# A change to a kernel

A Trainium2 kernel in raw Bass. Each change is traced through the code before it is run; then its result is given, and at the end why.

## The inputs

The reference program's inputs, by name, type and shape:

~~~text
x: float32 [512, 512]
src: int32 [16896]
dst: int32 [16896]
edge_type_2: int32 [16896]
L0_gnn_Wq: float32 [512, 512]
L0_gnn_bq: float32 [512]
L0_gnn_Wk: float32 [512, 512]
L0_gnn_bk: float32 [512]
L0_gnn_Wv: float32 [512, 512]
L0_gnn_bv: float32 [512]
L0_gnn_Wo: float32 [512, 512]
L0_gnn_bo: float32 [512]
L0_gnn_W1: float32 [512, 1024]
L0_gnn_b1: float32 [1024]
L0_gnn_W2: float32 [1024, 512]
L0_gnn_b2: float32 [512]
L0_gnn_g1: float32 [512]
L0_gnn_be1: float32 [512]
L0_gnn_g2: float32 [512]
L0_gnn_be2: float32 [512]
L1_gnn_lin_W: float32 [512, 512]
L1_gnn_lin_b: float32 [512]
L1_gnn_lin_a: float32 [512]
L1_gnn_conv_W1: float32 [2, 512, 512]
L1_gnn_conv_b1: float32 [2, 512]
L1_gnn_conv_a: float32 [2]
L1_gnn_conv_W2: float32 [2, 512, 512]
L1_gnn_conv_b2: float32 [2, 512]
L1_gnn_bn_gamma: float32 [2, 512]
L1_gnn_bn_beta: float32 [2, 512]
L2_gnn_W: float32 [512, 512]
L2_gnn_b: float32 [512]
L3_gnn_basis1: float32 [30, 512, 512]
L3_gnn_att1: float32 [2, 30]
L3_gnn_gate_w1: float32 [2, 512, 1]
L3_gnn_root1: float32 [512, 512]
L3_gnn_bias1: float32 [512]
L3_gnn_basis2: float32 [30, 512, 512]
L3_gnn_att2: float32 [2, 30]
L3_gnn_gate_w2: float32 [2, 512, 1]
L3_gnn_root2: float32 [512, 512]
L3_gnn_bias2: float32 [512]
~~~

## The kernel

This version passes the check below. Parts that the changes do not touch are left out, as marked.

~~~python
from contextlib import ExitStack
import concourse.bass as bass
import numpy as np
from concourse import mybir
F32 = mybir.dt.float32
F32R = mybir.dt.float32r
BF16 = mybir.dt.bfloat16
F16 = mybir.dt.float16
I32 = mybir.dt.int32
ALU = mybir.AluOpType
ACT = mybir.ActivationFunctionType
P = 128
N = 512
D = 512
C = D // P
HEADS = 8
HD = D // HEADS
# ... lines 18 to 34 left out
RELS = 2
KB = C * BASES
Q = RELS * C
COLT = 4
UNITS = P // COLT
# ... lines 40 to 44 left out
STEP_UNITS = 3
LATE = 1
ATTENTION_BATCHES = (EARLY_UNITS + GAP_UNITS + 2 * C * STEP_UNITS) // BATCH
WEIGHTS = ("q", "k", "v", "o", "f1a", "f1b", "f2a", "f2b", "lin",
           "c1_0", "c2_0", "c1_1", "c2_1", "gcn", "root1", "root2")
PLACE = {"q": 0, "k": 1, "v": 2, "o": 3, "f1a": "hT", "f1b": "landing", "f2a": "hT", "f2b": 0, "lin": 1,
         "c1_0": "landing", "c2_0": "hT", "c1_1": "landing", "c2_1": "hT", "gcn": "landing", "root1": 2,
# ... lines 52 to 58 stand in the diff
             "c2_0": ("ff2_psum", C), "c1_1": ("weight_parts", 4 * C),
             "c2_1": ("weight_parts", 5 * C), "gcn": ("weight_parts", 6 * C),
             "root1": ("c2_1_psum", C), "root2": ("c2_1_psum", C)}
T_ORDER = ("h1T", "hT2", "agg0", "agg1", "agg2")
ROWS = ("bv", "bo", "g1", "be1", "b2", "g2", "be2", "lin_b", "lin_a", "gcn_b", "bias1", "bias2")
RSLOTS = 5
COLS = {}
for _name, _n in (("bq", C), ("bk", C), ("b1", 2 * C), ("c1b", 2 * C), ("c2b", 2 * C), ("gam", 2 * C),
                  ("bet", 2 * C), ("gw1", RELS * C), ("gw2", RELS * C)):
    COLS[_name] = sum(n for _, n in COLS.values()), _n
NCOLS = sum(n for _, n in COLS.values())
def build(nc, x, src, dst, etype, weights, rows, cols, alphas, att, basis, scratch, out):
    with ExitStack() as ctx:
# ... lines 72 to 74 left out
        def sem(name):
            if name not in names:
                names[name] = ctx.enter_context(nc.semaphore(name))
            return names[name]
        bank = [ctx.enter_context(nc.psum_tensor(f"bank{i}", [P, N], F32)) for i in range(4)]
        sbank = ctx.enter_context(nc.psum_tensor("sbank", [P, HEADS, N // 2], F32))
        bank += [sbank[:, 2 * i:2 * i + 2, :].rearrange("p a n -> p (a n)") for i in range(4)]
        def places(*uses):
            made = []
            for use in uses[:-1]:
                with ExitStack() as early:
                    made += [early.enter_context(nc.sbuf_tensor(*t)) for t in use]
            return made + [ctx.enter_context(nc.sbuf_tensor(*t)) for t in uses[-1]]
        xr = sb("xr", [P, C, D])
        hr = sb("hr", [P, C, D])
        hT = sb("hT", [P, C, D])
        qkw, hT_hi, hT_lo = places(
            [("qkw", [P, 2 * C, D], F32)], [("hT_hi", [P, C, D], F32R), ("hT_lo", [P, C, D], F32R)])
        no_edge, row_sum, sum_tmp, adj, adjT_r = places(
            [("no_edge", [P, C, N], BF16), ("row_sum", [P, 2, N // 2], F32), ("sum_tmp", [P, 2, N // 2], F32)],
# ... lines 95 to 125 stand in the diff
        colsb = sb("colsb", [P, NCOLS])
        alph = sb("alph", [P, 2])
        ident = sb("ident", [P, P])
        never = sb("never", [P, P], BF16)
        bq8 = sb("bq8", [P, C])
        stat = sb("stat", [P, 8, C, 12])
        gcn_s = sb("gcn_s", [P, C, 8])
        gate = sb("gate", [P, 2, C, RELS])
# ... lines 134 to 139 left out
        hot_s = cnt[:, :, :, :].rearrange("p r c n -> p (r c n)").bitcast(BF16).rearrange("p (r n) -> p r n", r=HOT)
        hot_d = adjT[:, 0:2, :].rearrange("p a n -> p (a n)").bitcast(BF16).rearrange("p (r n) -> p r n", r=HOT)
        packed = adjT[:, 3, :].bitcast(I32)
        digits = s01[:, :, :].bitcast(I32)
# ... lines 144 to 146 left out
        def row(name):
            return rring[:, ROWS.index(name) % RSLOTS, :]
        def weight(name):
            slot = PLACE[name]
            if slot in ("hT", "landing"):
                return (hT if slot == "hT" else landing)[:, :, :]
            return (wring01, wring23)[slot // 2][:, slot % 2, :, :]
# ... lines 154 to 159 stand in the diff
            eng.wait_ge(sem(f"row_slot{i % RSLOTS}_loaded"), 16 * (i // RSLOTS + 1))
        def need_weight(eng, name):
            place = [w for w in WEIGHTS if PLACE[w] == PLACE[name]]
            eng.wait_ge(sem(f"weight_{PLACE[name]}_loaded"), 16 * (place.index(name) + 1))
        def unit_bank(b):
            return bank[6 if b == 0 else 2 + b % 2 if b < ATTENTION_BATCHES + LATE else 6 + (b + LATE) % 2]
        def place_of(h):
            return 4 * (h // 4) + 2 * (h % 2) + h % 4 // 2
        def probs_of(it):
            return s01[:, (it % 2) * C:(it % 2 + 1) * C, :].rearrange("p c (a n) -> p (c a) n", a=2)
        def st(use, c, a, b=None):
            return stat[:, use, c, a:(a + 1 if b is None else b)]
        def norms(use, c):
            return 2 * C + 2 * c + use - 1 if use in (2, 3) else use * C + c + 1
        def blk(t, c):
            return slice(c * t, (c + 1) * t)
        with nc.Block() as block:
            @block.sync
            def _(sp):
                for i, e in enumerate((src, dst, etype)):
                    sp.dma_start(edge_i[:, i, :], e).then_inc(sem("edges_loaded"), 16)
# ... lines 181 to 185 left out
                for layer in range(2):
                    for c in range(C):
                        for r in range(RELS):
                            q = r * C + c
                            sp.dma_start(attw[c * BASES:(c + 1) * BASES, layer, 0, q:q + 1],
                                         att[layer, r, :].rearrange("(b a) -> b a", a=1)).then_inc(
                                             sem("att_loaded"), 16)
                for n in range(2 * UNITS + BATCH):
# ... lines 194 to 200 left out
                    if n % BATCH == BATCH - 1 and n >= 2 * BATCH - 1:
# ... lines 202 to 204 left out
                        for j in range(COLT):
                            at = j * UNITS + g * BATCH
                            sp.dma_start(scratch[layer, at:at + BATCH, :, :].rearrange("g q o -> (g q) o"),
                                         stage[32 * j:32 * j + 32, b % SLOTS, :]).then_inc(
                                             sem(f"w_stored{b % SLOTS}"), 16)
                for c in range(C):
                    sp.wait_ge(sem("rel1_out_sum"), c + 1)
                    sp.dma_start(out[:, c, :], hr[:, c, :]).then_inc(sem("out_stored"), 16)
                sp.wait_ge(sem("out_stored"), 16 * C)
            @block.gpsimd
            def _(pool):
                pool.memset(attw[:, :, :, :], 0.0).then_inc(sem("att_zero"), 1)
# ... lines 217 to 224 left out
                for i in range(4):
                    pool.dma_start(weight(WEIGHTS[i]), weights[i]).then_inc(sem(f"weight_{i}_loaded"), 16)
                pool.wait_ge(sem("att_loaded"), 16 * 2 * Q)
                for g in range(1, BATCH):
                    pool.tensor_copy(attw[0:KB, :, g, blk(Q, g)], attw[0:KB, :, 0, 0:Q]).then_inc(
# ... lines 230 to 233 left out
                def load_weight(name):
# ... lines 235 to 237 left out
                    pool.dma_start(weight(name), weights[i]).then_inc(sem(f"weight_{PLACE[name]}_loaded"), 16)
# ... lines 239 to 243 left out
                def load_w(layer):
                    for slot in range(SLOTS):
                        pool.wait_ge(sem(f"w_stored{slot}"), stored(slot, (layer + 1) * BATCHES))
                    if layer:
                        pool.wait_ge(sem("w_lo"), RELS)
# ... lines 249 to 269 left out
            def _(act):
                def root(use, c):
# ... lines 272 to 278 left out
                def turn(done, dest, c, base=4):
                    act.wait_ge(sem(done + "_psum"), c + 1)
                    act.copy(dest[:, :, blk(P, c)],
                             bank[base + c % 2][:, :].rearrange("p (f n) -> p f n", f=C)).then_inc(
                                 sem("T_hi" if done in T_ORDER else done), 1)
                def split_weight(name):
                    need_weight(act, name)
                    act.wait_ge(sem(PARTS[name][1]), PARTS[name][2])
                    if name == "c1_0":
                        act.wait_ge(sem("weight_parts"), 3 * C)
                    for k in range(C):
                        act.copy(weight_parts(name)[0][:, k, :], weight(name)[:, k, :]).then_inc(
                            sem("weight_hi"), 1)
                def take(done, dest, c, bias=0.0, func=ACT.Identity, b=None):
                    act.wait_ge(sem(done + "_psum"), c + 1)
# ... lines 294 to 296 left out
                def stage_units(n):
                    for u in (next(unit) for _ in range(n)):
# ... lines 299 to 304 left out
                        act.copy(stage[:, b % SLOTS, :], unit_bank(b)[:, :]).then_inc(
# ... lines 306 to 333 left out
                for n in range(ECH):
                    if on_act(n):
# ... lines 336 to 341 left out
                        act.activation(hot_d[:, n % HOT, :], distance[:, i % 2, :], ACT.Relu,
                                       scale=minus_w[:, n:n + 1], bias=weight_f[:, n:n + 1]).then_inc(
# ... lines 344 to 358 left out
                def invert(it):
# ... lines 360 to 362 left out
                    act.activation(row_sum[:, 1, :], row_sum[:, 1, :], ACT.Exp, scale=-1.0).then_inc(
                        sem("row_inverse"), 1)
                def take_scores(it):
                    act.wait_ge(sem("scores_psum"), 4 * it + 2)
                    act.copy(softmax_tmp[:, :, :], sbank[:, 0:4, :]).then_inc(sem("scores"), 1)
# ... lines 368 to 410 left out
                def batch_norm(l, c):
                    act.wait_ge(sem(f"bnb{l}"), c + 1)
                    act.activation(s1[:, c, :], s1[:, c, :], ACT.Relu, scale=st(4 + l, c, 10),
                                   bias=st(4 + l, c, 11)).then_inc(sem(f"bn{l}"), 1)
                def x3_hi(c):
                    act.wait_ge(sem("x3_psum"), c + 1)
                    act.copy(x_hi[:, :, blk(P, c)],
                             bank[4 + c % 2][:, :].rearrange("p (f n) -> p f n", f=C)).then_inc(sem("x3_hi"), 1)
                for c in range(C):
# ... lines 420 to 422 left out
                    act.copy(hT_hi[:, c, :], bank[C + c][:, :]).then_inc(sem("T_hi"), 1)
                split_weight("c2_0")
                for l in range(2):
# ... lines 426 to 429 left out
                    split_weight("gcn" if l else "c1_1")
                    take(f"c2_{l}", s1[:, 0, :], 0, col("c2b", l * C))
                    take(f"c2_{l}", s1[:, 1, :], 1, col("c2b", l * C + 1))
                    root(4 + l, 0)
                    root(4 + l, 1)
                    take(f"c2_{l}", s1[:, 2, :], 2, col("c2b", l * C + 2))
                    batch_norm(l, 0)
                    root(4 + l, 2)
                    batch_norm(l, 1)
                    take(f"c2_{l}", s1[:, 3, :], 3, col("c2b", l * C + 3))
                    if l == 0:
                        batch_norm(0, 2)
                        root(4, 3)
# ... lines 443 to 452 left out
                        split_weight("c2_1")
                        stage_units(2)
                    else:
                        batch_norm(1, 2)
                        root(5, 3)
# ... lines 458 to 462 left out
                root(6, 0)
                for c in range(C):
                    if c + 1 < C:
                        root(6, c + 1)
                    act.wait_ge(sem("gcn_nb"), c + 1)
                    act.activation(hr[:, c, :], xr[:, c, :], ACT.Relu, scale=gcn_s[:, c, 3:4],
                                   bias=gcn_s[:, c, 4:5]).then_inc(sem("h_gcn"), 1)
                    act.wait_ge(sem("h_gcn"), c + 1)
                    act.copy(x_hi[:, c, :], hr[:, c, :]).then_inc(sem("h_gcn_hi"), 1)
                    if c == 0:
# ... lines 473 to 500 stand in the diff
                                   bias=st(7, c, 10)).then_inc(sem("h_rel0"), 1)
# ... lines 502 to 538 stand in the diff
                def step(ins):
                    steps[0] += 1
                    ins.then_inc(sem("dve_step"), 1)
                    return steps[0]
                def after(n):
                    dve.wait_ge(sem("dve_step"), n)
                dve.wait_ge(sem("edges_loaded"), 48)
                dve.tensor_copy(src_f, edge_i[:, 0, :]).then_inc(sem("edge_step"), 1)
                dve.tensor_scalar(dst_part[:, 0, :], edge_i[:, 1, :], P - 1, None, ALU.bitwise_and).then_inc(
                    sem("edge_step"), 1)
                dve.tensor_scalar(dst_part[:, 1, :], edge_i[:, 1, :], P.bit_length() - 1, None,
                                  ALU.logical_shift_right).then_inc(sem("edge_step"), 1)
                dve.tensor_scalar(rel1, edge_i[:, 2, :], 0.0, None, ALU.not_equal).then_inc(sem("edge_step"), 1)
                dve.wait_ge(sem("edge_step"), 4)
                dve.tensor_copy(dst_lo, dst_part[:, 0, :]).then_inc(sem("edge_step"), 1)
                dve.scalar_tensor_tensor(field, rel1, float(C), dst_part[:, 1, :], ALU.mult, ALU.add).then_inc(
                    sem("edge_step"), 1)
                dve.wait_ge(sem("edge_step"), 6)
                dve.tensor_scalar(edge_w[:, :], field, -FBITS * 2.0 ** 23, 127 * 2.0 ** 23, ALU.mult,
# ... lines 558 to 579 left out
                def take_v(c):
# ... lines 581 to 583 left out
                    dve.tensor_tensor(vr[:, c, :], bank[c][:, :], row("bv"), ALU.add).then_inc(sem("v"), 1)
# ... lines 585 to 593 left out
                def plus_bo(c):
# ... lines 595 to 597 left out
                    dve.tensor_tensor(hr[:, c, :], hr[:, c, :], row("bo"), ALU.add).then_inc(sem("h_plus_bo"), 1)
# ... lines 599 to 629 left out
                NH = N // 2
# ... lines 631 to 645 left out
                with dve.If(fits < 1):
# ... lines 647 to 649 left out
                    dve.tensor_copy(dst_f, edge_i[:, 1, :]).then_inc(sem("slow_step"), 1)
                    for r in range(RELS):
# ... lines 652 to 661 left out
                        for c in range(C):
                            dve.tensor_copy(cnt[:, r, c, :], bank[c][:, :]).then_inc(sem("slow_copied"), 1)
                    dve.wait_ge(sem("slow_copied"), RELS * C)
                    for c in range(C):
                        find_no_edge(cnt[:, 0, c, :], cnt[:, 1, c, :], c, "slow_step")
                    dve.wait_ge(sem("slow_counted"), RELS + 4)
                    dve.tensor_copy(tmp[:, :, :], sbank[:, 0:4, :]).then_inc(sem("slow_step"), 1)
                    dve.wait_ge(sem("slow_step"), 1 + RELS + C + 1)
                    dve.tensor_tensor(tmp[:, :, :], tmp[:, :, :], sbank[:, 4:8, :], ALU.max).then_inc(
                        sem("slow_step"), 1)
                    dve.wait_ge(sem("slow_step"), 1 + RELS + C + 2)
                    dve.tensor_tensor(tmp[:, 0:2, :], tmp[:, 0:2, :], tmp[:, 2:4, :], ALU.max).then_inc(
                        sem("slow_step"), 1)
                    dve.wait_ge(sem("slow_step"), 1 + RELS + C + 3)
                    dve.tensor_tensor(tmp[:, 0, :], tmp[:, 0, :], tmp[:, 1, :], ALU.max).then_inc(
                        sem("slow_step"), 1)
                    dve.wait_ge(sem("slow_step"), 1 + RELS + C + 4)
                def split_weight(name, ks=range(C)):
                    hi, lo = weight_parts(name)
                    i = IN_PARTS.index(name)
                    for k in ks:
                        dve.wait_ge(sem("weight_hi"), i * C + k + 1)
                        dve.tensor_tensor(lo[:, k, :], weight(name)[:, k, :], hi[:, k, :].bitcast(F32),
                                          ALU.subtract).then_inc(sem("weight_parts"), 1)
                def T_lo(done, c, base=4):
                    dve.wait_ge(sem("T_hi"), T_ORDER.index(done) * C + c + 1)
                    if done in ("h1T", "hT2"):
                        dve.tensor_tensor(hT_lo[:, :, blk(P, c)],
                                          bank[base + c % 2][:, :].rearrange("p (f n) -> p f n", f=C),
                                          hT_hi[:, :, blk(P, c)].bitcast(F32), ALU.subtract).then_inc(sem(done), 1)
                    else:
                        at = C + c if done == "agg0" else c
                        dve.tensor_tensor(hT_lo[:, c, :], bank[at][:, :], hT_hi[:, c, :].bitcast(F32),
                                          ALU.subtract).then_inc(sem(done), 1)
                def centre(it):
# ... lines 697 to 699 left out
                    for half in range(2):
                        heads = slice(4 * half, 4 * half + 4)
                        dve.tensor_tensor(sc[:, heads, :], sbank[:, heads, :],
                                          tmp[:, 0:1, :].to_broadcast([P, 4, NH]), ALU.subtract).then_inc(
# ... lines 704 to 751 left out
                for c in range(C):
                    dve.wait_ge(sem("h1T_psum"), c + 1)
                    dve.tensor_tensor(vr[:, c, :], vr[:, c, :], row("b2"), ALU.add).then_inc(sem("h1_plus_b2"), 1)
# ... lines 755 to 758 left out
                dve.wait_ge(sem("adjT"), C)
                for c in range(C):
                    dve.tensor_copy(adjT_r[:, c, :], adjT[:, c, :]).then_inc(sem("adjT_r"), 1)
                def split(x, c, done):
                    after(step(dve.tensor_copy(x_hi[:, c, :], x[:, c, :])))
                    dve.tensor_tensor(x_lo[:, c, :], x[:, c, :], x_hi[:, c, :].bitcast(F32),
                                      ALU.subtract).then_inc(sem(done), 1)
# ... lines 766 to 794 left out
                split_weight("c2_0")
# ... lines 796 to 803 left out
                def x3_lo(c):
                    dve.wait_ge(sem("x3_hi"), c + 1)
                    dve.tensor_tensor(x_lo[:, :, blk(P, c)], bank[4 + c % 2][:, :].rearrange("p (f n) -> p f n", f=C),
                                      x_hi[:, :, blk(P, c)].bitcast(F32), ALU.subtract).then_inc(sem("x3"), 1)
                for l in range(2):
                    for c in range(C):
                        dve.wait_ge(sem(f"c1_{l}_sum"), c + 1)
                        after(step(dve.tensor_scalar(vr[:, c, :], s0[:, c, :], 0.0, alph[:, l:l + 1], ALU.min,
                                                     ALU.mult)))
                        after(step(dve.scalar_tensor_tensor(vr[:, c, :], s0[:, c, :], 0.0, vr[:, c, :], ALU.max,
                                                            ALU.add)))
                        split(vr, c, f"c1_{l}")
# ... lines 816 to 823 left out
                    if l == 0:
                        x3_lo(1)
                        split_weight("c1_1", (0, 1))
                        x3_lo(2)
                        T_lo("agg1", 0)
                        split_weight("c1_1", (2,))
                        x3_lo(3)
                        split_weight("c1_1", (3,))
                        for c in range(1, C):
                            T_lo("agg1", c)
                        split_weight("c2_1")
                for c in range(C + 2):
                    if c < C:
                        dve.wait_ge(sem("x4_psum"), c + 1)
                        dve.tensor_tensor(xr[:, c, :], xr[:, c, :], bank[c][:, :], ALU.add).then_inc(
                            sem("x5"), 1)
                        dve.wait_ge(sem("x5"), c + 1)
                        norm_stats(6, xr[:, c, :], c)
                    if 1 <= c <= C:
                        dve.wait_ge(sem("dinv"), 1)
                        dve.wait_ge(sem("rstd"), norms(6, c - 1))
                        scale, bias = gcn_s[:, c - 1, 3:4], gcn_s[:, c - 1, 4:5]
                        after(step(dve.tensor_scalar(scale, st(6, c - 1, 9), gcn_s[:, c - 1, 2:3], None, ALU.mult)))
                        dve.tensor_scalar(bias, st(6, c - 1, 6), scale, -1.0, ALU.mult, ALU.mult).then_inc(
                            sem("gcn_nb"), 1)
                    if c >= 2:
                        dve.wait_ge(sem("h_gcn_hi"), c - 1)
                        dve.tensor_tensor(x_lo[:, c - 2, :], hr[:, c - 2, :], x_hi[:, c - 2, :].bitcast(F32),
                                          ALU.subtract).then_inc(sem("h_gcn_parts"), 1)
                need_row(dve, "gcn_b")
# ... lines 854 to 859 stand in the diff
                                                        ALU.mult, ALU.add)))
                    after(step(dve.scalar_tensor_tensor(s1[:, c, :], s0[:, c, :], 0.01, s0[:, c, :], ALU.mult,
                                                        ALU.max)))
                    dve.wait_ge(sem("h_gcn"), c + 1)
                    dve.tensor_tensor(xr[:, c, :], xr[:, c, :], s1[:, c, :], ALU.add).then_inc(sem("x6"), 1)
                    dve.wait_ge(sem("x6"), c + 1)
# ... lines 866 to 919 stand in the diff
                    dve.tensor_tensor(hr[:, c, :], bank[c][:, :], xr[:, c, :], ALU.add).then_inc(
                        sem("rel1_out_sum"), 1)
            @block.tensor
            def _(pe):
                def turn(src, c, ready, done, free=None, base=4):
                    pe.wait_ge(sem(ready), c + 1)
                    if c >= 2:
                        pe.wait_ge(sem(done), c - 1)
                    elif free:
                        pe.wait_ge(sem(free), C)
                    for f in range(C):
                        mm = pe.transpose(bank[base + c % 2][:, blk(P, f)], src[:, c, blk(P, f)], ident[:, :])
                    mm.then_inc(sem(done + "_psum"), 1)
                unit = iter(range(2 * UNITS))
                def units(n):
                    for u in (next(unit) for _ in range(n)):
# ... lines 936 to 941 left out
                        for j in range(COLT):
                            mm = pe.matmul(unit_bank(b)[32 * j:32 * j + 32, :], attw[0:KB, u // UNITS, g, :],
                                           bring[0:KB, u % BATCH, j, :], start=(g == 0), stop=(g == BATCH - 1),
                                           tile_position=(0, 32 * j), skip_group_check=True)
                        mm.then_inc(sem("basis_used"), 1)
# ... lines 947 to 949 left out
                def parts_tile(a, b, c, k, t_major):
                    for i, j in ((0, 0), (0, 1), (1, 0)):
                        lhs, rhs = (b[j], a[i]) if t_major else (a[i], b[j])
                        mm = pe.matmul(bank[c][:, :], lhs[:, k, blk(P, c)], rhs[:, k, :],
                                       start=(k == 0 and i == j), stop=(k == C - 1 and i == 1))
                    return mm
                def need_parts(wname):
                    pe.wait_ge(sem("weight_parts"), (IN_PARTS.index(wname) + 1) * C)
                def parts_stage(wname, x, ready, done, order=None, t_major=True):
                    need_parts(wname)
                    seen = 0
                    for c, k in order or IN_PAIRS:
                        need = max(k, c) + 1
                        if ready and need > seen:
                            pe.wait_ge(sem(ready), need)
                            seen = need
                        mm = parts_tile(x, weight_parts(wname), c, k, t_major)
                        if k == C - 1:
                            mm.then_inc(sem(done), 1)
                hT_parts, x_parts = (hT_hi, hT_lo), (x_hi, x_lo)
                def aggregate(ready, done, order=IN_PAIRS, cs=range(C), first_bank=0):
                    def both(dt, counts):
                        seen = 0
                        for c, k in order:
                            if c not in cs:
                                continue
                            need = (k if order is ALL_BANKS else max(k, c)) + 1
                            if ready and need > seen:
                                seen = need
                                pe.wait_ge(sem(ready), seen)
                            for i, x in enumerate((x_hi, x_lo)):
                                mm = pe.matmul(bank[first_bank + c][:, :], x[:, k, blk(P, c)].bitcast(dt), counts[:, k, :],
                                               start=(k == 0 and i == 0), stop=(k == C - 1 and i == 1))
                            if k == C - 1:
                                mm.then_inc(sem(done), 1)
# ... lines 985 to 994 left out
                def qkv_tile(t):
# ... lines 996 to 1001 left out
                    for k in range(C):
                        a, b = ((w[:, k, blk(P, c)], hT[:, k, :]) if which < 2 else
                                (hT[:, k, blk(P, c)], w[:, k, :]))
                        mm = pe.matmul(bank[c][:, :], a, b, start=(k == 0), stop=(k == C - 1))
                    mm.then_inc(sem("qkv"[which] + "_psum"), 1)
# ... lines 1007 to 1018 left out
                NH = N // 2
# ... lines 1020 to 1040 left out
                def attend(it):
# ... lines 1042 to 1046 left out
                    for h in range(HEADS):
                        at = HD * (h % 2)
                        mm = pe.matmul(bank[h // 4][at:at + HD, blk(NH, h // 2 % 2)], vr[:, m, blk(HD, h)],
# ... lines 1050 to 1052 left out
                    mm.then_inc(sem("pv_used"), 1)
# ... lines 1054 to 1067 left out
                with pe.If(fits < 1):
# ... lines 1069 to 1071 left out
                    for r in range(RELS):
                        if r:
                            pe.wait_ge(sem("slow_copied"), C)
                        for c in range(C):
                            mm = pe.matmul(bank[c][:, :], zeros[:, 0:P], zeros[:, :], start=True, stop=False)
                        mm.then_inc(sem("slow_used"), 1)
                        with pe.Fori(0, ECH) as n:
                            pe.wait_ge(sem("slow_hot"), n * 2 + (2 * ECH * r + 2))
                            for c in range(C):
                                mm = pe.matmul(bank[c][:, :], slow_d[:, blk(P, c)], slow_s, start=False, stop=False)
                            mm.then_inc(sem("slow_used"), 1)
                        for c in range(C):
                            mm = pe.matmul(bank[c][:, :], zeros[:, 0:P], zeros[:, :], start=False, stop=True)
                        mm.then_inc(sem("slow_counted"), 1)
                    pe.wait_ge(sem("slow_step"), 1 + RELS + C)
# ... lines 1087 to 1090 left out
                def project(c):
# ... lines 1092 to 1096 left out
                    for k in range(C):
                        mm = pe.matmul(bank[C + c][:, :], qT[:, k, blk(P, c)], weight("o")[:, k, :], start=(k == 0),
                                       stop=(k == C - 1))
                    mm.then_inc(sem("o_psum"), 1)
# ... lines 1101 to 1129 left out
                for c in range(C):
                    if c == C - 1:
                        turn(hr, 0, "h2", "hT2", "adjT")
                        turn(hr, 1, "h2", "hT2", "adjT")
                    for k in range(2 * C):
                        pe.wait_ge(sem("ff1"), max(k + 1, C + c + 1))
                        mm = pe.matmul(bank[c][:, :], s01[:, k, blk(P, c)], (w_a if k < C else w_b)[:, k % C, :],
                                       start=(k == 0), stop=(k == 2 * C - 1))
                    mm.then_inc(sem("ff2_psum"), 1)
                need_parts("lin")
                def lin_tile(c):
                    pe.wait_ge(sem("hT2"), c + 1)
                    pe.wait_ge(sem("x1"), c + 1)
                    for k in range(C):
                        mm = parts_tile(hT_parts, weight_parts("lin"), c, k, False)
                    mm.then_inc(sem("lin_psum"), 1)
                lin_tile(0)
                turn(hr, 2, "h2", "hT2")
                lin_tile(1)
                turn(hr, 3, "h2", "hT2")
# ... lines 1150 to 1157 left out
                parts_stage("c2_0", x_parts, "c1_0", "c2_0_psum")
                def aggregate_column(c):
                    pe.wait_ge(sem("x3"), c + 1)
                    aggregate(None, "agg1_psum", order=BY_TILE, cs=(c,))
                turn(s1, 0, "bn0", "x3", "hT2")
                turn(s1, 1, "bn0", "x3", "hT2")
                units(2)
                aggregate_column(0)
                turn(s1, 2, "bn0", "x3")
                aggregate_column(1)
                turn(s1, 3, "bn0", "x3")
# ... lines 1169 to 1171 left out
                parts_stage("c1_1", hT_parts, "agg1", "c1_1_psum")
                parts_stage("c2_1", x_parts, "c1_1", "c2_1_psum")
                units(2)
                pe.wait_ge(sem("c2_1"), C)
                for f in range(C):
                    pe.wait_ge(sem("bn1"), f + 1)
                    for c in range(C):
                        mm = pe.transpose(bank[c][:, blk(P, f)], s1[:, f, blk(P, c)], ident[:, :])
                        if f == C - 1:
                            mm.then_inc(sem("x4_psum"), 1)
                units(4)
                pe.wait_ge(sem("x5"), C)
                aggregate("h_gcn_parts", "agg2_psum", order=ALL_BANKS)
                units(2)
                parts_stage("gcn", hT_parts, "agg2", "gcn_psum", t_major=False)
                def gates(layer, c):
                    pe.wait_ge(sem(f"relT{layer}"), c + 1)
                    for k in range(C):
# ... lines 1190 to 1261 stand in the diff
    import concourse.bacc as bacc
    from concourse.bass_utils import run_bass_kernel_spmd
    i = {k: np.asarray(v) for k, v in inputs.items()}
    edge = {k: np.ascontiguousarray(i[k].reshape(ECH, P).T) for k in ("src", "dst", "edge_type_2")}
    w1, w2 = i["L0_gnn_W1"], i["L0_gnn_W2"]
    conv1, conv2 = i["L1_gnn_conv_W1"], i["L1_gnn_conv_W2"]
    weights = np.stack([_chunked(w) for w in (
        i["L0_gnn_Wq"], i["L0_gnn_Wk"], i["L0_gnn_Wv"], i["L0_gnn_Wo"], w1[:, :D], w1[:, D:], w2[:D], w2[D:],
# ... lines 1270 to 1274 left out
    cols = np.concatenate([i[k].reshape(-1, P).T for k in (
        "L0_gnn_bq", "L0_gnn_bk", "L0_gnn_b1", "L1_gnn_conv_b1", "L1_gnn_conv_b2", "L1_gnn_bn_gamma",
        "L1_gnn_bn_beta")] + [
            i[k][:, :, 0].reshape(RELS, C, P).transpose(2, 1, 0).reshape(P, -1)
            for k in ("L3_gnn_gate_w1", "L3_gnn_gate_w2")], axis=1)
    basis = np.concatenate([
        i[k].reshape(BASES, C, COLT, UNITS, D).transpose(3, 1, 0, 2, 4).reshape(UNITS, KB, COLT, D)
# ... lines 1282 to 1290 left out
    scratch = nc.dram_tensor("w_scratch", (2, P, Q, D), F32, kind="Internal").ap()
    out = nc.dram_tensor("out_0", (P, C, D), F32, kind="ExternalOutput").ap()
    build(nc, *args, scratch, out)
    r = run_bass_kernel_spmd(nc, [{f"in_{k}": a for k, a in arrays.items()}], core_ids=[0])
    return np.ascontiguousarray(r.results[0]["out_0"].transpose(1, 0, 2)).reshape(N, D)
~~~

## The check

Each version is built for the chip and then run in the instruction-level simulator with its race detector on. The run must end, and the outputs must be finite and agree with the reference within bounds. A version can fail by a data race, a semaphore race, a deadlock, NaN or inf, wrong values, a read of memory that it has not written, or a refusal by the build. The simulator fills memory that was never written with NaN and refuses most reads of bytes that still belong to an earlier tile.

## Change 1, to the kernel above

~~~diff
--- before.py
+++ after.py
@@ -52,7 +52,7 @@
          "root2": 3}
 PARTS = {"f1a": (0, "k_psum", C), "f1b": (1, "o_psum", C), "lin": (1, "ff1_psum", 2 * C),
          "c1_0": (0, "ff2_psum", C), "c2_0": (1, "lin_psum", C), "c1_1": (0, "c1_0_psum", C),
-         "c2_1": (1, "c2_0_psum", C), "gcn": (0, "c1_1_psum", C)}
+         "c2_1": (1, "c2_0_psum", C), "gcn": (0, "c1_1_psum", C), "root1": (None, "agg2_psum", C), "root2": (None, "root_psum", C)}
 IN_PARTS = tuple(PARTS)
 LAST_READ = {"f1a": ("v_psum", C), "f1b": ("v_psum", C), "f2a": ("weight_parts", C),
              "c1_0": ("weight_parts", 2 * C), "f2b": ("ff1_psum", C), "lin": ("ff1_psum", C),
@@ -95,31 +95,32 @@
             [("adj", [P, C, N], F32)], [("adjT_r", [P, C, N], F32R)])
         qT, kT = qkw[:, 0:C, :], qkw[:, C:2 * C, :]
         cnt = sb("cnt", [P, 2, C, N])
-        vr, adjT, G0_hi, G0_lo = places(
+        vr, adjT, xT_hi, xT_lo = places(
             [("vr", [P, C, D], F32), ("adjT", [P, C, N], F32)],
-            [("G0_hi", [P, C, D], F32R), ("G0_lo", [P, C, D], F32R)])
-        s01, gated0_hi, gated0_lo = places(
+            [("xT_hi", [P, C, D], F32R), ("xT_lo", [P, C, D], F32R)])
+        s01, y0_hi, y0_lo = places(
             [("s01", [P, 2 * C, D], F32)],
-            [("gated0_hi", [P, C, D], F32R), ("gated0_lo", [P, C, D], F32R)])
+            [("y0_hi", [P, C, D], F32R), ("y0_lo", [P, C, D], F32R)])
         s0, s1 = s01[:, 0:C, :], s01[:, C:2 * C, :]
         bring, w_hi, w_lo = places(
             [("bring", [P, BATCH, COLT, D], F32)],
             [("w_hi", [P, 2 * C, D], F32R), ("w_lo", [P, 2 * C, D], F32R)])
-        stage, attw, _, landing, G1_hi, G1_lo = places(
+        stage, attw, _, landing, y1_hi, y1_lo = places(
             [("stage", [P, SLOTS, D], F32), ("attw", [P, 2, BATCH, 32], F32),
              ("unused2", [P, D - 2 * BATCH * 32], F32), ("landing", [P, C, D], F32)],
-            [("G1_hi", [P, C, D], F32R), ("G1_lo", [P, C, D], F32R)])
+            [("y1_hi", [P, C, D], F32R), ("y1_lo", [P, C, D], F32R)])
         wring01, w0_hi, w0_lo = places(
             [("wring01", [P, 2, C, D], F32)], [("w0_hi", [P, C, D], F32R), ("w0_lo", [P, C, D], F32R)])
         wring23, w1_hi, w1_lo = places(
             [("wring23", [P, 2, C, D], F32)], [("w1_hi", [P, C, D], F32R), ("w1_lo", [P, C, D], F32R)])
         cnt_r = (w0_hi, w0_lo)
-        softmax_tmp, edge_i, dst_part, edge_f, edge_w, _, gated1_hi, gated1_lo = places(
+        softmax_tmp, edge_i, dst_part, edge_f, edge_w, _, root_hi, root_lo = places(
             [("softmax_tmp", [P, C, N // 2], F32), ("edge_i", [P, 3, ECH], I32),
              ("dst_part", [P, 2, ECH], I32), ("edge_f", [P, 5, ECH], F32), ("edge_w", [P, ECH], I32),
              ("unused", [P, 2 * C * D - C * N // 2 - 11 * ECH], F32)],
-            [("gated1_hi", [P, C, D], F32R), ("gated1_lo", [P, C, D], F32R)])
-        x_hi, x_lo = gated1_hi, gated1_lo
+            [("root_hi", [P, C, D], F32R), ("root_lo", [P, C, D], F32R)])
+        x_hi, x_lo = root_hi, root_lo
+        Y_parts = ((y0_hi, y0_lo), (y1_hi, y1_lo))
         src_f, dst_lo, rel1, field, minus_w = (edge_f[:, a, :] for a in range(5))
         weight_f = edge_w[:, :].bitcast(F32)
         rring = sb("rring", [P, RSLOTS, D])
@@ -154,6 +155,8 @@
         def stored(slot, groups):
             return sum(b % SLOTS == slot for b in range(groups)) * COLT * 16
         def weight_parts(name):
+            if PARTS[name][0] is None:
+                return root_hi, root_lo
             return ((w0_hi, w0_lo), (w1_hi, w1_lo))[PARTS[name][0]]
         def need_row(eng, name):
             i = ROWS.index(name)
@@ -473,28 +476,32 @@
                         stage_units(4)
                 for c in range(C):
                     take("agg2", hT_hi[:, c, :], c)
+                split_weight("root1")
                 stage_units(2)
                 def gates(layer, c):
                     act.wait_ge(sem("gates_psum"), layer * C + c + 1)
                     act.activation(gate[:, layer, c, :], bank[4 + c % 2][:, 0:RELS], ACT.Sigmoid).then_inc(
                         sem("sigmoid"), 1)
-                def gated(layer, c):
-                    act.wait_ge(sem("sigmoid"), layer * C + c + 1)
-                    for rel, g in enumerate((gated0_hi, gated1_hi)):
-                        act.activation(g[:, c, :], hr[:, c, :], ACT.Copy,
-                                       scale=gate[:, layer, c, rel:rel + 1]).then_inc(sem("gated_hi"), 1)
-                def G_hi(layer, rel):
+                def rel_turn(layer, c):
+                    act.wait_ge(sem(f"relT{layer}_psum"), c + 1)
+                    turned = bank[4 + c % 2][:, :].rearrange("p (f n) -> p f n", f=C)
+                    act.copy(hT[:, :, blk(P, c)], turned).then_inc(sem(f"relT{layer}"), 1)
+                    act.wait_ge(sem(f"relT{layer}"), c + 1)
+                    act.copy(xT_hi[:, :, blk(P, c)], hT[:, :, blk(P, c)]).then_inc(sem("xT_hi"), 1)
+                def Y_hi(layer, rel):
                     for c in range(C):
-                        act.wait_ge(sem(f"G{rel}_psum"), layer * C + c + 1)
-                        act.copy((G0_hi, G1_hi)[rel][:, c, :], bank[rel * C + c][:, :]).then_inc(sem("G_hi"), 1)
+                        act.wait_ge(sem("sigmoid"), layer * C + c + 1)
+                        act.wait_ge(sem("Y_psum"), (layer * RELS + rel) * C + c + 1)
+                        act.activation(Y_parts[rel][0][:, c, :], bank[C + c][:, :], ACT.Copy,
+                                       scale=gate[:, layer, c, rel:rel + 1]).then_inc(sem("Y_hi"), 1)
                 def split_w(layer, rel):
                     if layer:
-                        act.wait_ge(sem("rel_psum"), C)
+                        act.wait_ge(sem("Y_psum"), (rel + 1) * C)
                     else:
                         act.wait_ge(sem("basis_used"), 2 * UNITS)
                     act.wait_ge(sem("w_loaded"), 16 * (layer + 1))
                     act.copy(w_hi[:, blk(C, rel), :], qkw[:, blk(C, rel), :]).then_inc(sem("w_hi"), 1)
-                act.wait_ge(sem("weight_parts"), len(IN_PARTS) * C)
+                act.wait_ge(sem("weight_parts"), (IN_PARTS.index("gcn") + 1) * C)
                 def relu7(c):
                     act.wait_ge(sem("nbias7"), c + 1)
                     act.activation(hr[:, c, :], xr[:, c, :], ACT.Relu, scale=st(7, c, 9),
@@ -502,37 +509,35 @@
                 root(7, 0)
                 root(7, 1)
                 relu7(0)
-                turn("relT0", hT, 0)
+                rel_turn(0, 0)
                 root(7, 2)
                 relu7(1)
                 stage_units(2)
-                turn("relT0", hT, 1)
+                rel_turn(0, 1)
                 root(7, 3)
                 relu7(2)
                 relu7(3)
                 gates(0, 0)
                 gates(0, 1)
                 stage_units(2)
-                turn("relT0", hT, 2)
-                turn("relT0", hT, 3)
+                rel_turn(0, 2)
+                rel_turn(0, 3)
+                split_w(0, 0)
                 gates(0, 2)
                 gates(0, 3)
-                for c in range(C):
-                    gated(0, c)
-                split_w(0, 0)
-                G_hi(0, 0)
                 split_w(0, 1)
                 for slot in range(SLOTS):
                     act.wait_ge(sem(f"w_stored{slot}"), stored(slot, 2 * BATCHES))
-                G_hi(0, 1)
-                for c in range(C):
-                    turn("relT1", hT, c)
+                Y_hi(0, 0)
+                Y_hi(0, 1)
+                split_weight("root2")
+                split_w(1, 0)
+                split_w(1, 1)
+                for c in range(C):
+                    rel_turn(1, c)
                     gates(1, c)
-                    gated(1, c)
-                split_w(1, 0)
-                G_hi(1, 0)
-                split_w(1, 1)
-                G_hi(1, 1)
+                Y_hi(1, 0)
+                Y_hi(1, 1)
             @block.vector
             def _(dve):
                 steps = [0]
@@ -854,6 +859,11 @@
                 split_weight("gcn")
                 for c in range(C):
                     T_lo("agg2", c)
+                split_weight("root1")
+                def xT_lo_part(layer, c):
+                    dve.wait_ge(sem("xT_hi"), layer * C + c + 1)
+                    dve.tensor_tensor(xT_lo[:, :, blk(P, c)], hT[:, :, blk(P, c)],
+                                      xT_hi[:, :, blk(P, c)].bitcast(F32), ALU.subtract).then_inc(sem("xT"), 1)
                 for c in range(C):
                     dve.wait_ge(sem("gcn_psum"), c + 1)
                     after(step(dve.scalar_tensor_tensor(s0[:, c, :], bank[c][:, :], gcn_s[:, c, 2:3], row("gcn_b"),
@@ -866,54 +876,48 @@
                     norm_stats(7, xr[:, c, :], c)
                     if c:
                         nbias(7, c - 1)
+                    if c >= 2:
+                        xT_lo_part(0, c - 2)
                 nbias(7, C - 1)
+                xT_lo_part(0, 2)
+                xT_lo_part(0, 3)
                 need_row(dve, "bias1")
                 need_row(dve, "bias2")
-                def gated_lo(layer, c):
-                    for rel, (hi, lo) in enumerate(((gated0_hi, gated0_lo), (gated1_hi, gated1_lo))):
-                        dve.wait_ge(sem("gated_hi"), (layer * C + c) * RELS + rel + 1)
-                        dve.scalar_tensor_tensor(lo[:, c, :], hr[:, c, :], gate[:, layer, c, rel:rel + 1],
+                def Y_lo(layer, rel):
+                    hi, lo = Y_parts[rel]
+                    for c in range(C):
+                        dve.wait_ge(sem("Y_hi"), (layer * RELS + rel) * C + c + 1)
+                        dve.scalar_tensor_tensor(lo[:, c, :], bank[C + c][:, :], gate[:, layer, c, rel:rel + 1],
                                                  hi[:, c, :].bitcast(F32), ALU.mult, ALU.subtract).then_inc(
-                                                     sem(f"gated{rel}"), 1)
-                def G_lo(layer, rel):
-                    hi, lo = ((G0_hi, G0_lo), (G1_hi, G1_lo))[rel]
-                    for c in range(C):
-                        dve.wait_ge(sem("G_hi"), (layer * RELS + rel) * C + c + 1)
-                        dve.tensor_tensor(lo[:, c, :], bank[rel * C + c][:, :], hi[:, c, :].bitcast(F32),
-                                          ALU.subtract).then_inc(sem(f"G{rel}"), 1)
+                                                     sem(f"Y{rel}"), 1)
                 def split_w(layer, rel):
                     dve.wait_ge(sem("w_hi"), layer * RELS + rel + 1)
                     dve.tensor_tensor(w_lo[:, blk(C, rel), :], qkw[:, blk(C, rel), :],
                                       w_hi[:, blk(C, rel), :].bitcast(F32), ALU.subtract).then_inc(
                                           sem("w_lo"), 1)
+                split_w(0, 0)
+                split_w(0, 1)
                 dve.wait_ge(sem("gcn_psum"), C)
-                for rel in range(RELS):
-                    dve.tensor_copy(cnt_r[rel][:, :, :], cnt[:, rel, :, :]).then_inc(sem("cnt_r"), 1)
-                for c in range(C):
-                    gated_lo(0, c)
-                split_w(0, 0)
-                G_lo(0, 0)
-                split_w(0, 1)
+                dve.tensor_copy(cnt_r[0][:, :, :], cnt[:, 0, :, :]).then_inc(sem("cnt_r"), 1)
+                Y_lo(0, 0)
+                dve.tensor_copy(cnt_r[1][:, :, :], cnt[:, 1, :, :]).then_inc(sem("cnt_r"), 1)
+                Y_lo(0, 1)
+                split_weight("root2")
                 for c in range(C):
                     dve.wait_ge(sem("h_rel0"), c + 1)
                     dve.tensor_tensor(xr[:, c, :], xr[:, c, :], row("bias2"), ALU.add).then_inc(
                         sem("x_plus_bias2"), 1)
-                G_lo(0, 1)
-                dve.wait_ge(sem("gated0"), C)
-                dve.wait_ge(sem("gated1"), C)
+                split_w(1, 0)
+                split_w(1, 1)
                 for c in range(C):
                     dve.wait_ge(sem("rel_psum"), c + 1)
                     after(step(dve.tensor_tensor(hr[:, c, :], bank[c][:, :], row("bias1"), ALU.add)))
                     dve.tensor_scalar(hr[:, c, :], hr[:, c, :], 0.0, None, ALU.max).then_inc(sem("rel0_out"), 1)
                     if c:
-                        gated_lo(1, c - 1)
-                gated_lo(1, C - 1)
-                split_w(1, 0)
-                G_lo(1, 0)
-                split_w(1, 1)
-                G_lo(1, 1)
-                dve.wait_ge(sem("gated0"), 2 * C)
-                dve.wait_ge(sem("gated1"), 2 * C)
+                        xT_lo_part(1, c - 1)
+                xT_lo_part(1, C - 1)
+                Y_lo(1, 0)
+                Y_lo(1, 1)
                 dve.wait_ge(sem("x_plus_bias2"), C)
                 for c in range(C):
                     dve.wait_ge(sem("rel_psum"), C + c + 1)
@@ -1190,72 +1194,82 @@
                         mm = pe.matmul(bank[4 + c % 2][:, 0:RELS], hT[:, k, blk(P, c)],
                                        col(f"gw{layer + 1}", k * RELS, RELS), start=(k == 0), stop=(k == C - 1))
                     mm.then_inc(sem("gates_psum"), 1)
-                def G(layer, rel, ks):
-                    parts = ((gated0_hi, gated0_lo), (gated1_hi, gated1_lo))[rel]
-                    def rounds(dt, counts):
-                        for k in ks:
-                            pe.wait_ge(sem(f"gated{rel}"), layer * C + k + 1)
-                            for f in range(C):
-                                if k == 0 and layer and not rel:
-                                    pe.wait_ge(sem("rel0_out"), f + 1)
-                                for i, g in enumerate(parts):
-                                    mm = pe.matmul(bank[rel * C + f][:, :], g[:, k, blk(P, f)].bitcast(dt),
-                                                   counts[:, k, :], start=(k == 0 and i == 0),
-                                                   stop=(k == C - 1 and i == 1))
-                                if k == C - 1:
-                                    mm.then_inc(sem(f"G{rel}_psum"), 1)
+                def rel_root(layer, c):
+                    need_parts(f"root{layer + 1}")
+                    pe.wait_ge(sem("xT"), layer * C + c + 1)
+                    for k in range(C):
+                        for i, j in ((0, 0), (0, 1), (1, 0)):
+                            mm = pe.matmul(bank[c][:, :], (xT_hi, xT_lo)[i][:, k, blk(P, c)],
+                                           (root_hi, root_lo)[j][:, k, :], start=(k == 0 and i == j), stop=False)
+                    mm.then_inc(sem("root_psum"), 1)
+                def Y_tiles(layer, rel):
+                    pe.wait_ge(sem("w_lo"), RELS * layer + rel + 1)
+                    if not rel:
+                        pe.wait_ge(sem("sigmoid"), (layer + 1) * C)
+                    for c in range(C):
+                        if rel:
+                            pe.wait_ge(sem("Y0"), layer * C + c + 1)
+                        for k in range(C):
+                            for i, j in ((0, 0), (0, 1), (1, 0)):
+                                mm = pe.matmul(bank[C + c][:, :], (xT_hi, xT_lo)[i][:, k, blk(P, c)],
+                                               (w_hi, w_lo)[j][:, rel * C + k, :], start=(k == 0 and i == j),
+                                               stop=(k == C - 1 and i == 1))
+                        mm.then_inc(sem("Y_psum"), 1)
+                def gather(layer, rel, cs):
+                    def both(dt, counts):
+                        for c in cs:
+                            for k in range(C):
+                                for i, y in enumerate(Y_parts[rel]):
+                                    mm = pe.matmul(bank[c][:, :], counts[:, k, blk(P, c)], y[:, k, :].bitcast(dt),
+                                                   start=False, stop=(rel == RELS - 1 and k == C - 1 and i == 1))
+                            if rel == RELS - 1:
+                                mm.then_inc(sem("rel_psum"), 1)
+                    pe.wait_ge(sem(f"Y{rel}"), (layer + 1) * C)
                     with pe.If(fits < 1):
-                        rounds(F32, cnt[:, rel, :, :])
+                        both(F32, cnt[:, rel, :, :])
                     with pe.Else():
-                        pe.wait_ge(sem("cnt_r"), RELS)
-                        rounds(F32R, cnt_r[rel])
-                def rel_tile(layer, c):
-                    w = weight(f"root{layer + 1}")
-                    pe.wait_ge(sem("G0"), layer * C + c + 1)
-                    for k in range(C):
-                        pe.matmul(bank[c][:, :], hT[:, k, blk(P, c)], w[:, k, :], start=(k == 0), stop=False)
-                    if c == 0:
-                        pe.wait_ge(sem("w_lo"), RELS * (layer + 1))
-                        pe.wait_ge(sem("G1"), (layer + 1) * C)
-                    for rel, (g_hi, g_lo) in enumerate(((G0_hi, G0_lo), (G1_hi, G1_lo))):
-                        for k in range(C):
-                            for a, b in ((g_hi, w_hi), (g_hi, w_lo), (g_lo, w_hi)):
-                                mm = pe.matmul(bank[c][:, :], a[:, k, blk(P, c)], b[:, rel * C + k, :],
-                                               start=False, stop=(rel == 1 and k == C - 1 and a is g_lo))
-                    mm.then_inc(sem("rel_psum"), 1)
-                def turn_rel(layer, ready, c, free):
+                        pe.wait_ge(sem("cnt_r"), rel + 1)
+                        both(F32R, cnt_r[rel])
+                def turn_rel(layer, ready, c):
                     if c >= 2:
                         pe.wait_ge(sem("sigmoid"), layer * C + c - 1)
-                    turn(hr, c, ready, f"relT{layer}", free)
-                turn_rel(0, "h_rel0", 0, "x5")
+                    turn(hr, c, ready, f"relT{layer}")
+                turn_rel(0, "h_rel0", 0)
                 units(2)
-                turn_rel(0, "h_rel0", 1, "x5")
+                turn_rel(0, "h_rel0", 1)
                 gates(0, 0)
+                rel_root(0, 0)
                 gates(0, 1)
                 units(2)
-                turn_rel(0, "h_rel0", 2, None)
-                turn_rel(0, "h_rel0", 3, None)
+                turn_rel(0, "h_rel0", 2)
+                rel_root(0, 1)
+                turn_rel(0, "h_rel0", 3)
+                rel_root(0, 2)
                 gates(0, 2)
                 gates(0, 3)
+                rel_root(0, 3)
                 pe.wait_ge(sem("stage_ready"), 2 * BATCHES)
-                G(0, 0, range(C))
-                G(0, 1, range(C))
-                need_weight(pe, "root1")
-                rel_tile(0, 0)
-                rel_tile(0, 1)
-                for c in range(C - 1):
-                    turn_rel(1, "rel0_out", c, "G1")
-                    gates(1, c)
-                    if c + 2 < C:
-                        rel_tile(0, c + 2)
-                G(1, 0, (0,))
-                turn_rel(1, "rel0_out", C - 1, None)
-                gates(1, C - 1)
-                G(1, 0, range(1, C))
-                G(1, 1, range(C))
-                need_weight(pe, "root2")
-                for c in range(C):
-                    rel_tile(1, c)
+                Y_tiles(0, 0)
+                Y_tiles(0, 1)
+                gather(0, 0, range(C))
+                gather(0, 1, range(C - 1))
+                turn_rel(1, "rel0_out", 0)
+                gather(0, 1, (C - 1,))
+                turn_rel(1, "rel0_out", 1)
+                rel_root(1, 0)
+                gates(1, 0)
+                gates(1, 1)
+                turn_rel(1, "rel0_out", 2)
+                rel_root(1, 1)
+                turn_rel(1, "rel0_out", 3)
+                rel_root(1, 2)
+                gates(1, 2)
+                gates(1, 3)
+                rel_root(1, 3)
+                Y_tiles(1, 0)
+                Y_tiles(1, 1)
+                gather(1, 0, range(C))
+                gather(1, 1, range(C))
 def _chunked(w):
     return np.ascontiguousarray(w.reshape(C, P, -1).transpose(1, 0, 2))
 def kernel(**inputs):
~~~

### Trace

1. Inventory, in diff order.
 - PARTS gains root1 and root2 with place None; IN_PARTS grows from 8 to 10 names.
 - Aliases: xT over vr/adjT, y0 over s01, y1 over stage/attw/landing, root over softmax_tmp and so on (also x_hi/x_lo). `weight_parts` gets a None branch.
 - ACT: splits of root1 and root2; rel_turn, Y_hi; split_w waits on Y_psum; the weight_parts wait becomes gcn's count.
 - DVE: root splits, xT_lo_part, Y_lo, cnt_r in two steps.
 - PE: rel_root (banks 0-3), Y_tiles (banks 4-7), gather (banks 0-3); turn_rel loses its free argument.

2. Split counters. root1 has index 8 and root2 index 9. ACT makes weight_hi 33-36 for root1, and DVE waits for `i * C + k + 1` = 33..36; root2 gives 37..40. need_parts asks 36 and 40. ACT's early wait is (7+1)*4 = 32, gcn's count, so it does not demand the two later splits. The counts agree.

3. Does root1 overwrite live x_hi/x_lo? ACT waits agg2_psum 4, PE's last read of x_parts; DVE writes root_lo after weight_hi. For root2 ACT waits root_psum 4, when all four layer-0 rel_root tiles have read the root parts. need_weight sits inside ACT's split, so the removed PE need_weight is covered through weight_parts. root1 and root2 lie in slots 2 and 3 (wring23), while cnt_r lies in wring01: disjoint.

4. Who still uses the bytes of xT when rel_turn(0,0) writes them, earlier than G0 did? vr was last split for c1_1, which PE consumed before c2_1; adjT can at latest feed agg2. h_rel0 lies behind gcn_psum, behind agg2. hT held the c2_1 weight, whose split precedes 32 weight_parts, the count ACT waits for. Closed.

5. y0 and y1. s0/s1 are last read by DVE before x6, hence before h_rel0 and Y_psum. For y1, ACT waits every w_stored for 2*BATCHES and basis_used 2*UNITS = 64 (attw); landing's gcn weight was read before weight_parts 32. w_hi over bring sits behind the same basis_used wait.

6. Layer 0 waits, tried as a cycle. DVE at c=2 does norm_stats(7,2), nbias(7,1), then xT_lo_part(0,0), which needs xT_hi 1. ACT reaches rel_turn(0,0) after root(7,1) and relu7(0), needing nbias7 1, made at c=1. PE turn_rel(0,0) needs only h_rel0 1. At c=3 xT_lo_part(0,1) needs rel_turn(0,1); ACT before it needs root(7,2) and relu7(1), supplied at c=2. nbias(7,3) then follows, freeing relu7(3) and the two gates. PE turn_rel(0,2) needs sigmoid 1 and h_rel0 3; rel_root(0,1) needs xT 2. ACT's split_w(0,0), ahead of gates(0,2), needs basis_used 64: PE issued its last units before turn_rel(0,2). No cycle is visible. The pool's tail, which loads root1 and w, is left out.

7. PSUM banks 0-3. rel_root(0,c) starts on bank c while DVE reads gcn from it? It waits xT c+1, which DVE makes after it has waited for its own read of bank c. In layer 1, xT 4+c+1 follows rel0_out c, after the `after(step(...))` read. start is true only for k=0, i=j=0; all else accumulates, and the PSUM page of the Trainium skill says the clear covers only that bank and the written quadrants. Groups in banks 4-7 do not disturb it.

8. PSUM banks 4-7. Y_tiles(0,0) waits sigmoid 4 (turns and gates read from 4 and 5), and PE has waited stage_ready 2*BATCHES (6 and 7). Y_tiles(0,1) tile c waits Y0 c+1, behind both ACT's and DVE's reads. turn_rel(1,0) has no free wait; is bank 4 idle? It waits rel0_out 1, behind rel_psum 1, behind gather(0,1), which waited Y1 = 4. Y_tiles(1,0) waits sigmoid 8. DVE reads a bank only after Y_hi, so no two engines meet there.

9. Layer 1 trips. ACT does rel_turn(1,0), gates(1,0), rel_turn(1,1). PE does turn 0, gather tile 3, turn 1, rel_root(1,0) at xT 5, gates(1,0). DVE makes xT 5 at c=1, after rel0_out 2, needing xT_hi 5, already made. Turn 2 needs sigmoid 5; turn 3 needs rel0_out 4 and sigmoid 6. DVE at c=3 makes rel0_out 4 before it waits xT_hi 7. rel_root(1,3) comes after gates(1,3), and DVE makes xT 8 from xT_hi 8. All waits are met.

10. Layer 1 overwrites. xT_hi is rewritten after split_w(1,1) waited Y_psum 8, the last Y_tiles read. w_hi half 0 waits Y_psum 4, half 1 waits 8. qkw is reloaded after w_lo 2. y0 is rewritten after Y_psum 9, issued behind both gathers; the Trainium skill's TensorE page says matmuls complete in program order. hT's old readers are finished: xT 4 was waited for by PE, and ACT took gates_psum 4.

11. Arithmetic. rel_root and Y_tiles contract features, giving [nodes c, D]; Y is scaled by the source node's gate, then gather's lhsT `counts[:, k, blk(P, c)]` contracts source chunk k to destination c. This reorders (A·gx)W into A·g(xW), equal in exact arithmetic. lo = bank*gate - hi, with one PSUM input, as VectorE requires. Y_psum counts (layer*2+rel)*4+c+1 match Y_tiles.

12. One group now opens outside pe.If and closes inside either branch. Only one branch runs, so accumulation is right; whether a group check objects is not shown. The same group is not read before rel_psum.

13. Weighing: the riskiest new access is turn_rel(1,0) into bank 4 without a free wait, closed by `pe.wait_ge(sem(f"Y{rel}"), (layer + 1) * C)`. Residual risk lies in the unseen pool order and the branch-crossing group. The forecast is a pass.

Verdict before the run: it passes the check (chance of passing: 82 in 100).

### Result

The version passed the check. It also gave the right result on a Trainium2 chip.

## Why change 1 passed

A near version failed with a data race:

~~~text
PsumBankConflict: PSUM bank conflict (core 0): DVE READ(sbank) and the earlier Activation READ(sbank) both use PSUM bank 4, partitions 0-31, and nothing orders them: the earlier instruction is Activation instruction #376 and engine DVE is only synchronized with Activation instructions through #375.
Prior Instruction I-1181 : ACT TensorCopy out=[dt.float32@hT_set:[[2048, 128], [512, 4], [1, 128]]] in=[dt.float32@sbank_set:[[2048, 128], [1, 512]]]  update:S[relT0]++1
[cut]
~~~

From that version to this one:

~~~diff
--- before.py
+++ after.py
@@ -486,6 +486,7 @@
                     act.wait_ge(sem(f"relT{layer}_psum"), c + 1)
                     turned = bank[4 + c % 2][:, :].rearrange("p (f n) -> p f n", f=C)
-                    act.copy(xT_hi[:, :, blk(P, c)], turned).then_inc(sem("xT_hi"), 1)
                     act.copy(hT[:, :, blk(P, c)], turned).then_inc(sem(f"relT{layer}"), 1)
+                    act.wait_ge(sem(f"relT{layer}"), c + 1)
+                    act.copy(xT_hi[:, :, blk(P, c)], hT[:, :, blk(P, c)]).then_inc(sem("xT_hi"), 1)
                 def Y_hi(layer, rel):
                     for c in range(C):
@@ -862,6 +863,5 @@
                 def xT_lo_part(layer, c):
                     dve.wait_ge(sem("xT_hi"), layer * C + c + 1)
-                    dve.tensor_tensor(xT_lo[:, :, blk(P, c)],
-                                      bank[4 + c % 2][:, :].rearrange("p (f n) -> p f n", f=C),
+                    dve.tensor_tensor(xT_lo[:, :, blk(P, c)], hT[:, :, blk(P, c)],
                                       xT_hi[:, :, blk(P, c)].bitcast(F32), ALU.subtract).then_inc(sem("xT"), 1)
                 for c in range(C):
@@ -1234,5 +1234,4 @@
                     if c >= 2:
                         pe.wait_ge(sem("sigmoid"), layer * C + c - 1)
-                        pe.wait_ge(sem("xT"), layer * C + c - 1)
                     turn(hr, c, ready, f"relT{layer}")
                 turn_rel(0, "h_rel0", 0)
~~~

The weakest place is `rel_turn` together with `xT_lo_part`, where one turned tile feeds both ACT and DVE. In the near version ACT copied `turned` into xT_hi first, raising `xT_hi`, and only then read the same bank again into hT. DVE, released by `xT_hi`, read that bank for xT_lo.

The message fits. The earlier instruction is ACT #376, the copy to hT that updates `relT0`, while DVE is ordered only through #375, which would be the xT_hi copy. The DVE read is not quoted, so it is likely the one in `xT_lo_part`.

The passing version reads the bank once, into hT. `act.wait_ge(sem(f"relT{layer}"), c + 1)` then orders the xT_hi copy, which reads hT. DVE subtracts from `hT[:, :, blk(P, c)]` after `xT_hi`, and so it never touches the bank. The PE's gate matmul in that bank follows `pe.wait_ge(sem(f"relT{layer}"), c + 1)`, after the only tile read.

The rule comes from the message, and the Trainium skill's PSUM page agrees: two different engines on one bank and quadrant collide, a ScalarE read against a VectorE read included. That page measured wrong data and an error on trn2. The near version on a chip was not run.

The trace in hindsight. The trace never took up the place that decides the case, namely whether DVE reads a PSUM bank in `xT_lo_part` while ACT still does. Step 8 comes nearest: "DVE reads a bank only after Y_hi, so no two engines meet there". That is true of banks 4 to 7 in the relation part, but the step does not name the hT source that makes it so. The bank reuse and wait counts of steps 6 to 10 recount correctly.

The result settles step 12's doubt: the group opened before `pe.If` and closed in a branch builds and passes the check. It also ends the doubt about the pool order in left-out lines, on which steps 6 and 13 rested.

To carry over. When a change makes a second engine take a low part from a PSUM tile that a first engine is copying, check that the semaphore releasing the second engine follows the first engine's last read of that bank and quadrant, or that the second engine reads an SBUF copy.
